# A change to a kernel

A Trainium2 kernel in raw Bass. Each change is traced through the code before it is run; then its result is given, and at the end why.

## The inputs

The reference program's inputs, by name, type and shape:

~~~text
L0_attn_x: float32 [8, 256, 128]
L0_attn_Wqkv: float32 [128, 384]
L0_attn_bqkv: float32 [384]
L0_attn_Wout: float32 [128, 128]
L0_attn_bout: float32 [128]
L0_attn_omega: float32 [2, 16, 8, 32]
L0_attn_quad_nodes: float32 [2]
L0_attn_quad_weights: float32 [2]
L0_ffn_wqkv: float32 [2, 128, 1536]
L0_ffn_q_scale: float32 [2, 64]
L0_ffn_k_scale: float32 [2, 64]
L0_ffn_wo: float32 [2, 512, 128]
L0_ffn_ln_g: float32 [2, 128]
L0_ffn_ln_b: float32 [2, 128]
L0_ffn_w1: float32 [2, 128, 682]
L0_ffn_b1: float32 [2, 682]
L0_ffn_w2: float32 [2, 341, 128]
L0_ffn_b2: float32 [2, 128]
~~~

## The kernel

This version passes the check below. Parts that the changes do not touch are left out, as marked.

~~~python
from contextlib import ExitStack
import concourse.bass as bass
import numpy as np
from concourse import mybir
P = 128
F32 = mybir.dt.float32
BF16 = mybir.dt.bfloat16
ALU = mybir.AluOpType
ACT = mybir.ActivationFunctionType
AXX = mybir.AxisListType.X
BATCH, SEQ, CH = 8, 256, 128
TILES = BATCH * SEQ // P
UPS = SEQ // P
DEPTH = 2
A_HEADS, A_DIM, A_M, A_R = 16, 8, 32, 2
A_FEAT = A_R * A_M
PAIRS = A_HEADS // 2
QUAD = 32
GH = P // QUAD
GROUPS = A_HEADS // GH
CLIP = 20.0
HEADS, DIM, WIN = 8, 64, 64
INNER = HEADS * DIM
HP = HEADS // 2
QK_SCALE = -8.0
KEYS = 2 * WIN
VCOL = DIM + 1
MASKED = 1e30
HID = CH * 4 * 2 // 3
HCH = -(-HID // P)
HLAST = HID - (HCH - 1) * P
EPS = 1e-5
def shape_constants():
# ... lines 34 to 36 left out
    freqs = t[:, None] * inv_freq[None, :]
    base = ((half + np.float32(0.4 * DIM)) / np.float32(1.4 * DIM)).astype(np.float32)
    power = (t - SEQ // 2) / np.float32(WIN // 2)
    scale = base[None, :] ** power[:, None]
    cos, sin = np.cos(freqs), np.sin(freqs)
    cos, sin = np.concatenate([cos, cos], 1), np.concatenate([-sin, sin], 1)
    scale = np.concatenate([scale, scale], 1)
    rot = np.stack([np.stack([cos * scale * QK_SCALE, cos / scale], 1),
                    np.stack([sin * scale * QK_SCALE, sin / scale], 1)], 0)
    rot = rot.reshape(2, UPS, P, 2, DIM).transpose(0, 2, 1, 3, 4).astype(np.float32)
    q = np.arange(WIN)[:, None] + WIN
    k = np.arange(KEYS)[None, :]
    seen = (k <= q) & (q <= k + WIN)
    mask = np.where(seen, 0.0, MASKED)
    first = np.where(seen & (k >= WIN), 0.0, MASKED)
    masks = np.stack([np.concatenate([first, mask]), np.concatenate([mask, mask])], 1)
    s = np.arange(P)
    causal = (s[:, None] <= s[None, :]).astype(np.float32)
    owner = (s[:, None] // A_DIM == np.arange(A_HEADS)[None, :]).astype(np.float32)
    node = ((s[:, None] // A_M) % A_R == np.arange(A_R)[None, :]).astype(np.float32)
    return {
        "c_rot_cos": np.ascontiguousarray(rot[0]), "c_rot_sin": np.ascontiguousarray(rot[1]),
        "c_masks": masks.astype(np.float32), "c_ident": np.eye(P, dtype=np.float32),
        "c_causal": causal, "c_owner": owner, "c_node": node,
    }
def build(nc, x, Wqkv, bqkv, Wout, bout, omega, nodes, weights, wqkv, q_scale, k_scale, wo, ln_g, ln_b,
          w1, b1, w2, b2, c_rot_cos, c_rot_sin, c_masks, c_ident, c_causal, c_owner, c_node, out):
    with ExitStack() as ctx:
        def sb(name, shape, dt=F32):
            return ctx.enter_context(nc.sbuf_tensor(name, shape, dt))
        def sem(name):
            return ctx.enter_context(nc.semaphore(name))
# ... lines 69 to 78 left out
        masks = sb("masks", [P, 2, 4, KEYS], BF16)
# ... lines 80 to 116 left out
        a_y = sb("a_y", [P, UPS, CH])
        b_wqkv = sb("b_wqkv", [P, 3 * INNER])
        b_wo = sb("b_wo", [P, HP, CH])
        qk_scale = sb("qk_scale", [P, DEPTH, 2, DIM])
        t_cos = sb("t_cos", [P, DEPTH * UPS, 2, DIM])
        t_sin = sb("t_sin", [P, DEPTH * UPS, 2, DIM])
        hT = sb("hT", [P, WIN + SEQ + 1])
        b_x = sb("b_x", [P, CH])
        b_sq = sb("b_sq", [P, 2 * INNER])
        b_ss = sb("b_ss", [P, 2 * HEADS])
        b_rn = sb("b_rn", [P, 2 * HEADS])
        b_qk_rot = sb("b_qk_rot", [P, 2 * INNER])
        b_ra = sb("b_ra", [P, 2 * INNER])
        b_rb = sb("b_rb", [P, 2 * INNER])
        b_qT = sb("b_qT", [P, HP, P])
        b_kz = sb("b_kz", [P, HP, 2, WIN + SEQ])
        b_v = sb("b_v", [P, 2, 2, HEADS, VCOL])
        b_mx = sb("b_mx", [P, HEADS])
        b_p = sb("b_p", [P, HEADS, KEYS])
        b_pT = sb("b_pT", [P, HEADS, P])
        b_rs = sb("b_rs", [P, HEADS])
        b_o = sb("b_o", [P, HEADS, DIM])
        b_oT = sb("b_oT", [P, HP, P])
        c_w1 = sb("c_w1", [P, 2, HCH * P])
        c_w2 = sb("c_w2", [P, HCH, CH])
        c_b1 = sb("c_b1", [P, 2, HCH])
# ... lines 143 to 157 left out
        wide = [ctx.enter_context(nc.psum_tensor(f"wide{i}", [P, 1024], F32)) for i in range(3)]
        bank = [ctx.enter_context(nc.psum_tensor(f"bank{i}", [P, 512], F32)) for i in range(2)]
# ... lines 160 to 166 left out
        zeroed = sem("zeroed")
# ... lines 168 to 216 left out
        mx_ready = sem("mx_ready")
        rs_ready = sem("rs_ready")
        bx_ready = sem("bx_ready")
        hT_ps = sem("hT_ps")
        hT_sb = sem("hT_sb")
        qk_ps = sem("qk_ps")
        sq_sb = sem("sq_sb")
        v_ps = sem("v_ps")
        v_sb = sem("v_sb")
        rot_ready = sem("rot_ready")
        qkT_ps = sem("qkT_ps")
        qT_sb = sem("qT_sb")
        kz_sb = sem("kz_sb")
        s_ps = sem("s_ps")
        p_exp = sem("p_exp")
        pT_ps = sem("pT_ps")
        pT_sb = sem("pT_sb")
        o_ps = sem("o_ps")
        o_ready = sem("o_ready")
# ... lines 236 to 256 left out
        f_normed = sem("f_normed")
        f_ready = sem("f_ready")
        FIRST_LOADS = 6
        X_LOADS = 2
        CONST_LOADS = 10 + 2 * DEPTH
        ATTN_LOADS = 2
        FFN_LOADS = 13
        TABLE_OPS = 3 * UPS * DEPTH
        ZEROED = 5
        B_SET = ZEROED + 1
        PARTS = 4
        STEPS_B = TILES
        STEPS_C = BATCH
        block = ctx.enter_context(nc.Block())
        def xt(buf, b, u=0, n=1):
            return buf[:, bass.ds(b * UPS + u, n), :]
        def flat(t):
            return t.rearrange("p a c -> p (a c)")
        def one(buf, b, u):
            return flat(xt(buf, b, u))
        @block.sync
        def _(sp):
# ... lines 279 to 295 left out
            for l in range(DEPTH):
                if l:
                    sp.wait_ge(wo_ps, l * STEPS_B)
                sp.dma_start(b_wqkv[:], wqkv[l]).then_inc(attn_w_loaded, 16)
                sp.dma_start(b_wo[:], wo[l].rearrange("(k p) n -> p k n", p=P)).then_inc(attn_w_loaded, 16)
                if l:
# ... lines 302 to 305 left out
                else:
                    sp.wait_ge(zeroed, ZEROED)
                for g in range(2):
                    sp.dma_start(c_w1[:, g, 0:HID], w1[l][:, g * HID:(g + 1) * HID]).then_inc(ffn_w_loaded, 16)
                    for c in range(HCH):
                        n = P if c < HCH - 1 else HLAST
                        at = g * HID + c * P
                        sp.dma_start(c_b1[0:n, g, c:c + 1], b1[l][at:at + n].unsqueeze(1)).then_inc(ffn_w_loaded, 16)
                sp.dma_start(c_w2[:, 0:HCH - 1, :],
                             w2[l][0:(HCH - 1) * P].rearrange("(k p) n -> p k n", p=P)).then_inc(ffn_w_loaded, 16)
# ... lines 316 to 326 left out
        def _(pool):
            G = nc.gpsimd
# ... lines 329 to 331 left out
            def inverse_root(out, x):
                shape = list(out.shape)
                G.tensor_tensor(x, x, power[:, 2:3].broadcast_to(shape), ALU.add)
                pool.drain()
                return G.tensor_tensor(out, x, power[:, 0:1].broadcast_to(shape), ALU.pow)
            def copied(out, x, b):
                if isinstance(b, int):
                    return G.tensor_tensor(out, x, power[:, 3:4].unsqueeze(2).broadcast_to(list(out.shape)), ALU.add)
                return G.tensor_copy(out, x)
            def inverse_norm(out, x):
                G.tensor_tensor(out, x, power[:, 0:1].broadcast_to(list(out.shape)), ALU.pow)
                pool.drain()
                return G.tensor_scalar(out, out, 1e12, None, ALU.min)
            def a_rstds(i, g):
                pool.wait_ge(a_var[i], g + 1)
                inverse_root(rstd[:, i], st2[:, i, :, 1]).then_inc(a_rstd[i], 1)
            def a_head_norms(g):
                pool.wait_ge(a_ss_ready, g + 1)
                inverse_norm(a_rn[:], a_ss[:]).then_inc(a_rn_ready, 1)
            def a_step(g, front, back, back2):
                if back2:
                    a_rstds(1, g - 2)
                if front:
                    a_head_norms(g + 1)
                if back:
                    a_rstds(0, g - 1)
            def x_rstds(i, tiles):
                pool.wait_ge(x_var, i + 1)
                inverse_root(x_rstd[:, tiles], x_st2[:, tiles, 1]).then_inc(x_rstd_ready, 1)
# ... lines 361 to 363 left out
            x_rstds(0, slice(0, UPS))
            for buf in (a_kz, a_vz):
                G.memset(buf[:], 0.0).then_inc(a_zeroed, 1)
            pool.wait_ge(a_zeroed, 2)
            G.memset(a_vz[:, :, :, A_DIM:A_DIM + 1], 1.0).then_inc(a_zeroed, 1)
            x_rstds(1, slice(UPS, TILES))
            a_head_norms(0)
            for buf in (c_w1, c_w2, c_b1, hT, b_kz):
                G.memset(buf[:], 0.0).then_inc(zeroed, 1)
            G.memset(b_v[:], 1.0).then_inc(zeroed, 1)
            pool.wait_ge(const_loaded, CONST_LOADS * 16)
            for l in range(DEPTH):
                for u in range(UPS):
                    at = l * UPS + u
                    G.tensor_tensor(t_cos[:, at], rot_cos[:, u], qk_scale[:, l], ALU.mult).then_inc(tables_ready, 1)
                    for half in range(2):
                        here = slice(half * DIM // 2, (half + 1) * DIM // 2)
                        there = slice((1 - half) * DIM // 2, (2 - half) * DIM // 2)
                        G.tensor_tensor(t_sin[:, at, :, here], rot_sin[:, u, :, here],
                                        qk_scale[:, l, :, there], ALU.mult).then_inc(tables_ready, 1)
            a_step(0, True, False, False)
# ... lines 385 to 392 left out
                def taken(m, b, u):
                    pool.wait_ge(hT_ps, m)
                    copied(b_x[:].unsqueeze(1), xt(xc, b, u), b).then_inc(bx_ready, 1)
                def head_norms(m):
                    pool.wait_ge(b_ss_ready, m + 1)
                    inverse_norm(b_rn[:], b_ss[:]).then_inc(b_rn_ready, 1)
# ... lines 399 to 409 left out
                def stream_out(b):
                    copied(c_x[:], xt(xc, b, 0, UPS), b).then_inc(cx_ready, 1)
                    pool.drain()
                    G.tensor_tensor(xt(xc, b, 0, UPS), c_x[:], c_b2[:].unsqueeze(1).broadcast_to([P, UPS, CH]),
                                    ALU.add).then_inc(xb_ready, 1)
                def rstds(m):
                    pool.wait_ge(c_var, m + 1)
                    inverse_root(c_rstd[:], c_st2[:, :, 1]).then_inc(c_rstd_ready, 1)
                def c_read(m):
                    pool.wait_ge(fT_ps, m)
                    pool.wait_ge(xb_ready, m)
# ... lines 421 to 446 left out
        def _(act):
            def copy(dst, src):
                return nc.scalar.activation(dst, src, ACT.Copy)
            def same(dst, src):
                return nc.scalar.activation(dst, src, ACT.Identity)
            act.wait_ge(quad_logs_in, 1)
            nc.scalar.activation(quad_t[:, 1], quad_t[:, 0], ACT.Ln).then_inc(quad_logs, 1)
            def a_squares(g):
                act.wait_ge(aqk_sb, (g + 1) * UPS)
                nc.scalar.activation(a_sq[:], a_qk[:], ACT.Square).then_inc(asq_sb, 1)
            def a_qkT_out(g):
                act.wait_ge(aqkT_ps, g + 1)
                copy(a_qkT[:], bank[0][:].rearrange("p (a t) -> p a t", a=2)).then_inc(aqkT_sb, 1)
            def a_pair_exp(g, p):
                act.wait_ge(feat_ps, g * PAIRS + p + 1)
                at = p % 2 * 512
                nc.scalar.activation(a_exp[:, p % 2], wide[0][:, at:at + 512].rearrange("p (a t) -> p a t", a=2),
                                     ACT.Exp, bias=feat_bias[:, 0:1]).then_inc(feat_exp, 1)
            def a_pair_off(g, p):
                act.wait_ge(aS_ps, g * PAIRS + p + 1)
                copy(a_S[:, p % 4, :, SEQ:SEQ + P],
                     wide[1][:, 512:512 + SEQ].rearrange("p (h t) -> p h t", t=P)).then_inc(aS_off, 1)
            def a_values(g):
                for u in range(UPS):
                    copy(a_vz[:, u, :, 0:A_DIM],
                         a_v[:, u].rearrange("p (h d) -> p h d", d=A_DIM)).then_inc(vz_ready, 1)
            def a_step(g, front, pairs, back):
                for k in range(PAIRS):
                    if k == 0 and front:
                        copy(xnT[:], xt(xnT_all, g + 1, 0, UPS)).then_inc(xnT_sb, 1)
                    if k == 0 and back or k > 0 and pairs:
                        a_pair_off(g, k - 1)
                    if k == 6 and back:
                        act.wait_ge(ao2_ps, g)
                        copy(a_oT2[:], bank[1][:, 0:SEQ]).then_inc(ao2_sb, 1)
                    if k < PAIRS - 1 and pairs:
                        a_pair_exp(g, k + 1)
# ... lines 484 to 487 left out
                    if k == 2 and back:
                        act.wait_ge(av_done, g)
                        if pairs:
                            act.wait_ge(av_sb, (g + 1) * UPS)
                            a_values(g)
                        copy(a_oT[:], wide[2][:].rearrange("p (g t) -> p g t", t=SEQ)).then_inc(aoT_sb, 1)
                    if k == 6 and front:
                        a_qkT_out(g + 1)
            act.wait_ge(xnT_ps, 1)
            copy(xnT[:], bank[0][:, 0:SEQ].rearrange("p (u t) -> p u t", u=UPS)).then_inc(xnT_sb, 1)
            a_squares(0)
            for i, (lo, hi) in enumerate(((UPS, UPS + 8), (UPS + 8, TILES))):
# ... lines 500 to 511 left out
            a_step(0, True, True, False)
            act.wait_ge(zeroed, B_SET)
            with act.Fori(1, BATCH - 1) as g:
                a_step(g, True, True, True)
            a_step(BATCH - 1, False, True, True)
            a_step(BATCH, False, False, True)
            with act.Fori(0, DEPTH) as l:
                def b_shifted(m, u):
                    act.wait_ge(hT_ps, m + 1)
                    at = WIN + u * P
                    copy(hT[0:64, at:at + P], bank[0][0:64, 0:P]).then_inc(hT_sb, 1)
                    copy(hT[64:P, at + 1:at + 1 + P], bank[0][64:P, 0:P]).then_inc(hT_sb, 1)
                def b_squares(m):
                    for a in range(2):
                        here = slice(a * INNER, (a + 1) * INNER)
                        act.wait_ge(qk_ps, m * 2 + 1 + a)
                        nc.scalar.activation(b_sq[:, here], wide[1][:, here], ACT.Square).then_inc(sq_sb, 1)
                def b_values(m, u):
                    act.wait_ge(v_ps, m + 1)
                    copy(b_v[:, u, :, :, 0:DIM],
                         wide[2][:].rearrange("p (w h d) -> p w h d", w=2, h=HEADS)).then_inc(v_sb, 1)
                def b_queries_keys(m, u):
                    act.wait_ge(qkT_ps, m + 1)
                    each = wide[0][:].rearrange("p (a k t) -> p a k t", a=2, t=P)
                    copy(b_qT[:], each[:, 0]).then_inc(qT_sb, 1)
                    at = WIN + u * P
                    copy(b_kz[0:DIM, :, 0, at:at + P], each[0:DIM, 1]).then_inc(kz_sb, 1)
                def b_exp(m, half):
                    if half == 0:
                        act.wait_ge(mx_ready, m + 1)
                    for h in range(half * HEADS // 2, (half + 1) * HEADS // 2):
                        last = nc.scalar.activation(b_p[:, h], wide[0][:, h * KEYS:(h + 1) * KEYS], ACT.Exp,
                                                    bias=b_mx[:, h:h + 1], scale=-1.0)
                    last.then_inc(p_exp, 1)
                def b_step(m, u, ahead1, ahead2):
                    b_exp(m, 0)
                    b_exp(m, 1)
                    if ahead2:
                        b_shifted(m + 2, u)
                    if ahead1:
                        b_values(m + 1, 1 - u)
                    act.wait_ge(pT_ps, m + 1)
                    copy(b_pT[:, 0:HEADS // 2],
                         wide[0][:, 0:512].rearrange("p (h t) -> p h t", t=P)).then_inc(pT_sb, 1)
                    if ahead2:
                        b_squares(m + 2)
                    if ahead1:
                        b_queries_keys(m + 1, 1 - u)
                    act.wait_ge(oT_ps, m + 1)
                    copy(b_oT[:], bank[0][:].rearrange("p (k t) -> p k t", t=P)).then_inc(oT_sb, 1)
                m0 = l * STEPS_B
                b_shifted(m0, 0)
                b_squares(m0)
                b_values(m0, 0)
                b_shifted(m0 + 1, 1)
                b_squares(m0 + 1)
                b_queries_keys(m0, 0)
                with act.Fori(0, BATCH - 1) as b:
# ... lines 570 to 573 left out
                def c_shifted(m):
                    act.wait_ge(fT_ps, m + 1)
                    same(hT[0:64, WIN:WIN + SEQ], wide[2][0:64, 512:512 + SEQ]).then_inc(fT_sb, 1)
                    same(hT[64:P, WIN + 1:WIN + 1 + SEQ], wide[2][64:P, 512:512 + SEQ]).then_inc(fT_sb, 1)
                def c_gelus(m, first):
                    act.wait_ge(w1_gate_ps, m + 1)
                    if not first:
                        act.wait_ge(act_ready, m * HCH)
                    for c in range(HCH):
                        last = nc.scalar.activation(c_gelu[:, c], wide[1][:, c * SEQ:(c + 1) * SEQ], ACT.Gelu,
                                                    bias=c_b1[:, 1, c:c + 1])
                    last.then_inc(gelu_sb, 1)
                def c_affine(m):
                    act.wait_ge(fhnT_ps, m + 1)
                    nc.scalar.activation(c_hT[:], bank[0][:, 0:SEQ], ACT.Identity, bias=c_lb[:],
                                         scale=c_lg[:]).then_inc(fhnT_sb, 1)
                def c_step(m, ahead, first=False):
                    if ahead >= 3:
                        c_shifted(m + 3)
                    if ahead >= 1:
                        c_gelus(m + 1, first)
                    if ahead >= 2:
                        c_affine(m + 2)
# ... lines 597 to 607 left out
        def _(dve):
            V = nc.vector
            def mult(out, a, b):
                return V.tensor_tensor(out, a, b, ALU.mult)
            def stats(tiles, st6, st2, own=True):
                if own:
                    dve.drain()
                for i, t in enumerate(tiles):
                    V.bn_stats(st6[:, i], t)
                dve.drain()
                for i in range(len(tiles)):
                    last = V.bn_aggr(st2[:, i], st6[:, i])
                return last
            def normalised(out, t, i, st2, rstd):
                return V.tensor_scalar(out, t, st2[:, i, 0:1], rstd[:, i:i + 1], ALU.subtract, ALU.mult)
            def then(ins):
                ins.then_inc(prep_dve, 1)
                prep_count[0] += 1
                dve.wait_ge(prep_dve, prep_count[0])
# ... lines 627 to 633 left out
            def x_normalised(i):
                return normalised(xn[:, i], x1[:, i], i, x_st2, x_rstd)
            def a_biased_qk(g):
                dve.wait_ge(aqkv_ps, g + 1)
                for u in range(UPS):
                    V.tensor_tensor(a_qk[:, u], bank[u][:, 0:2 * CH], a_bqkv[:, 0:2 * CH], ALU.add).then_inc(aqk_sb, 1)
            def a_biased_v(g, first=False):
                if not first:
                    dve.wait_ge(vz_ready, g * UPS)
                for u in range(UPS):
                    V.tensor_tensor(a_v[:, u], bank[u][:, 2 * CH:3 * CH], a_bqkv[:, 2 * CH:3 * CH],
                                    ALU.add).then_inc(av_sb, 1)
            def a_squared_norms(g):
                dve.wait_ge(asq_sb, g + 1)
                V.tensor_reduce(out=a_ss[:], in_=a_sq[:].rearrange("p u (h d) -> p (u h) d", d=A_DIM),
                                axis=AXX, op=ALU.add).then_inc(a_ss_ready, 1)
            def a_normalised(g):
                dve.wait_ge(a_rn_ready, g + 1)
                dve.wait_ge(aqk_sb, (g + 1) * UPS)
                for u in range(UPS):
                    r = a_rn[:, u * 2 * A_HEADS:(u + 1) * 2 * A_HEADS].unsqueeze(2)
                    mult(a_qkn[:, u].rearrange("p (h d) -> p h d", d=A_DIM),
                         a_qk[:, u].rearrange("p (h d) -> p h d", d=A_DIM),
                         r.broadcast_to([P, 2 * A_HEADS, A_DIM])).then_inc(aqkn_ready, 1)
            def a_pair_clip(g, p):
                dve.wait_ge(feat_exp, g * PAIRS + p + 1)
                V.tensor_scalar(a_qf[:, p % 2], a_exp[:, p % 2, 0], feat_ends[:, 0:1], feat_ends[:, 1:2],
                                ALU.max, ALU.min).then_inc(feat_clip, 1)
                for hh in range(2):
                    rows = slice(64 * hh, 64 * hh + 64)
                    V.tensor_scalar(a_kz[rows, p % 2, hh], a_exp[rows, p % 2, 1], feat_ends[rows, 0:1],
                                    feat_ends[rows, 1:2], ALU.max, ALU.min).then_inc(feat_clip, 1)
            def a_pair_diag(g, p):
                dve.wait_ge(aS_ps, g * PAIRS + p + 1)
                mult(a_S[:, p % 4, :, 0:SEQ].rearrange("p h (a t) -> p h a t", t=P),
                     wide[1][:, 0:512].rearrange("p (h a t) -> p h a t", h=2, t=P),
                     causal[:].unsqueeze(1).unsqueeze(1).broadcast_to([P, 2, 2, P])).then_inc(aS_diag, 1)
# ... lines 671 to 683 left out
            def a_projected(g):
                dve.wait_ge(ay_ps, g + 1)
                V.tensor_tensor(a_y[:], bank[1][:, 0:SEQ].rearrange("p (u c) -> p u c", u=UPS),
                                a_bout[:].unsqueeze(1).broadcast_to([P, UPS, CH]), ALU.add)
                stats([a_y[:, u] for u in range(UPS)], st6[:, 0], st2[:, 0]).then_inc(a_var[0], 1)
            def a_residual(g):
                dve.wait_ge(a_rstd[0], g + 1)
                for u in range(UPS):
                    normalised(a_y[:, u], a_y[:, u], u, st2[:, 0], rstd[:, 0])
                dve.drain()
                V.tensor_tensor(xt(x1, g, 0, UPS), xt(x1, g, 0, UPS), a_y[:], ALU.add)
                stats([one(x1, g, u) for u in range(UPS)], st6[:, 1], st2[:, 1]).then_inc(a_var[1], 1)
            def a_input2(g):
                dve.wait_ge(a_rstd[1], g + 1)
                for u in range(UPS):
                    ins = normalised(one(xc, g, u), one(x1, g, u), u, st2[:, 1], rstd[:, 1])
                ins.then_inc(xc_ready, 1)
# ... lines 701 to 735 left out
            dve.wait_ge(const_loaded, CONST_LOADS * 16)
            V.tensor_copy(masks[:], masks_f[:].unsqueeze(2).broadcast_to([P, 2, 4, KEYS])).then_inc(masks_ready, 1)
            V.tensor_copy(ident_bf[:], ident[:]).then_inc(masks_ready, 1)
            dve.wait_ge(root_ready, 1)
# ... lines 740 to 767 left out
            with dve.Fori(0, DEPTH) as l:
                each = "p (a h d) -> p a h d"
                halves = "p (a h b d) -> p a h b d"
                def table(t, u):
                    return t[:, bass.ds(l * UPS + u, 1)].rearrange("p o a d -> p (o a) d")
                def b_cosine(m, u, first=False):
                    if not first:
                        dve.wait_ge(rot_ready, m)
                    for a in range(2):
                        dve.wait_ge(sq_sb, m * 2 + 1 + a)
                        here = slice(a * INNER, (a + 1) * INNER)
                        mult(b_ra[:, here].rearrange("p (h d) -> p h d", d=DIM),
                             wide[1][:, here].rearrange("p (h d) -> p h d", d=DIM),
                             table(t_cos, u)[:, a].unsqueeze(1).broadcast_to([P, HEADS, DIM])).then_inc(rot_a, 1)
                def b_sine(m, u):
                    src = wide[1][:].rearrange(halves, a=2, h=HEADS, b=2)
                    dst = b_rb[:].rearrange(halves, a=2, h=HEADS, b=2)
                    for half in range(2):
                        sin = table(t_sin, u)[:, :, half * DIM // 2:(half + 1) * DIM // 2]
                        mult(dst[:, :, :, half, :], src[:, :, :, 1 - half, :],
                             sin.unsqueeze(2).broadcast_to([P, 2, HEADS, DIM // 2])).then_inc(rot_a, 1)
                def b_squared_norms(m):
                    V.tensor_reduce(out=b_ss[:], in_=b_sq[:].rearrange("p (h d) -> p h d", d=DIM),
                                    axis=AXX, op=ALU.add).then_inc(b_ss_ready, 1)
                def b_rotated(m):
                    dve.wait_ge(rot_a, m * 4 + 4)
                    V.tensor_tensor(b_ra[:], b_ra[:], b_rb[:], ALU.add).then_inc(rot_sum, 1)
                def b_normalised(m):
                    dve.wait_ge(rot_sum, m + 1)
                    dve.wait_ge(b_rn_ready, m + 1)
                    mult(b_qk_rot[:].rearrange("p (h d) -> p h d", d=DIM), b_ra[:].rearrange("p (h d) -> p h d", d=DIM),
                         b_rn[:].unsqueeze(2).broadcast_to([P, 2 * HEADS, DIM])).then_inc(rot_ready, 1)
                def b_odd_keys(m, u):
                    dve.wait_ge(qkT_ps, m + 1)
                    at = WIN + u * P
                    V.tensor_copy(b_kz[DIM:P, :, 1, at:at + P],
                                  wide[0][DIM:P, 512:1024].rearrange("p (k t) -> p k t", t=P)).then_inc(kz_sb, 1)
                def b_maximum(m):
                    dve.wait_ge(s_ps, m + 1)
                    V.tensor_reduce(out=b_mx[:], in_=wide[0][:].rearrange("p (h j) -> p h j", j=KEYS),
                                    axis=AXX, op=ALU.min).then_inc(mx_ready, 1)
                def b_weighted(m):
                    dve.wait_ge(o_ps, m + 1)
                    o_v = wide[2][:].rearrange("p (g c) -> p g c", c=512)[:, :, 0:4 * VCOL]
                    o_v = o_v.rearrange("p g (h d) -> p g h d", d=VCOL)
                    rs = b_rs[:].rearrange("p (g h) -> p g h", g=2).unsqueeze(3)
                    V.reciprocal(rs, o_v[:, :, :, DIM:VCOL]).then_inc(rs_ready, 1)
                    dve.wait_ge(rs_ready, m + 1)
                    mult(b_o[:].rearrange("p (g h) d -> p g h d", g=2), o_v[:, :, :, 0:DIM],
                         rs.broadcast_to([P, 2, HEADS // 2, DIM])).then_inc(o_ready, 1)
                def b_step(m, b, u, ahead1, ahead2):
                    dve.wait_ge(pT_ps, m + 1)
                    V.tensor_copy(b_pT[:, HEADS // 2:HEADS],
                                  wide[0][:, 512:1024].rearrange("p (h t) -> p h t", t=P)).then_inc(pT_sb, 1)
                    if ahead2:
                        b_cosine(m + 2, u)
                    if ahead1:
                        b_odd_keys(m + 1, 1 - u)
                    if ahead2:
                        b_squared_norms(m + 2)
                    b_weighted(m)
                    if ahead2:
                        b_sine(m + 2, u)
                    if ahead1:
                        b_maximum(m + 1)
                    if ahead2:
                        b_rotated(m + 2)
                    dve.wait_ge(wo_ps, m + 1)
                    V.tensor_tensor(one(xc, b, u), one(xc, b, u), bank[1][:, 0:CH],
                                    ALU.add).then_inc(attn_added, 1)
                    if ahead2:
                        b_normalised(m + 2)
# ... lines 840 to 856 left out
                def c_stats(m):
                    dve.wait_ge(fh_ps, m + 1)
                    stats(tiles, c_st6, c_st2, own=False).then_inc(c_var, 1)
                def c_normalised(m):
                    dve.wait_ge(c_rstd_ready, m + 1)
                    for u in range(UPS):
                        normalised(c_hn[:, u], tiles[u], u, c_st2, c_rstd).then_inc(fhn_ready, 1)
                def c_gated(m):
                    dve.wait_ge(w1_ps, m + 1)
                    dve.wait_ge(gelu_sb, m + 1)
                    for c in range(HCH):
                        V.scalar_tensor_tensor(out=c_act[:, c], in0=wide[0][:, c * SEQ:(c + 1) * SEQ],
                                               scalar=c_b1[:, 0, c:c + 1], in1=c_gelu[:, c],
                                               op0=ALU.add, op1=ALU.mult).then_inc(act_ready, 1)
                def c_added(m, b):
                    dve.wait_ge(xb_ready, m + 1)
                    V.tensor_tensor(xt(xc, b, 0, UPS), xt(xc, b, 0, UPS),
                                    wide[2][:, 0:SEQ].rearrange("p (u c) -> p u c", u=UPS),
                                    ALU.add).then_inc(xc_ready, 1)
                def c_step(m, b, ahead, first=False):
                    if ahead >= 2:
                        c_normalised(m + 2)
                    if ahead >= 3:
                        c_stats(m + 3)
                    if not first:
                        dve.wait_ge(w2_ps, m + 1)
                    if ahead >= 1:
                        c_gated(m + 1)
                    if not first:
                        c_added(m, b)
# ... lines 887 to 908 left out
        def _(pe):
            T = nc.tensor
            def x_turned(tiles, where, at):
                for i in tiles:
                    pe.wait_ge(xn_ready, i + 1)
                    last = T.transpose(where[:, (i - at) * P:(i - at + 1) * P], xn[:, i], ident[:])
                return last
            def a_qkv(g):
                pe.wait_ge(xnT_sb, g + 1)
                for u in range(UPS):
                    last = T.matmul(bank[u][:, 0:3 * CH], xnT[:, u], a_wqkv[:], start=True, stop=True)
                last.then_inc(aqkv_ps, 1)
            def a_qk_turned(g):
                pe.wait_ge(aqkn_ready, (g + 1) * UPS)
                for a in range(2):
                    for u in range(UPS):
                        last = T.transpose(bank[0][:, a * SEQ + u * P:a * SEQ + (u + 1) * P],
                                           a_qkn[:, u, a * CH:(a + 1) * CH], ident[:])
                last.then_inc(aqkT_ps, 1)
            def a_pair_feat(g, p):
                half = p % 2 * 512
                T.matmul(wide[0][:, half:half + 512], omega_pad[:, 2 * p:2 * p + 2, :].rearrange("p a f -> p (a f)"),
                         a_qkT[:].rearrange("p a t -> p (a t)"), start=True, stop=True).then_inc(feat_ps, 1)
            def a_pair_scores(g, p):
                pe.wait_ge(feat_clip, g * (3 * PAIRS) + 3 * p + 3)
                if not (p == 0 and isinstance(g, int) and g == 0):
                    pe.wait_ge(aS_diag, g * PAIRS + p)
                    pe.wait_ge(aS_off, g * PAIRS + p)
                for hh in range(2):
                    for keys, queries, at in ((1, 1, hh * SEQ), (0, 0, hh * SEQ + P), (0, 1, 512 + hh * P)):
                        last = T.matmul(wide[1][:, at:at + P], a_kz[:, p % 2, hh, keys * P:(keys + 1) * P],
                                        a_qf[:, p % 2, queries * P:(queries + 1) * P], start=True, stop=True)
                last.then_inc(aS_ps, 1)
            def a_values(g, grp):
                pe.wait_ge(aS_diag, g * PAIRS + 2 * grp + 2)
                pe.wait_ge(aS_off, g * PAIRS + 2 * grp + 2)
                for keys in range(UPS):
                    for j in range(GH):
                        p, hh = 2 * grp + j // 2, j % 2
                        weights = a_S[:, p % 4, hh, P:P + SEQ] if keys == 0 else a_S[:, p % 4, hh, 0:P]
                        last = T.matmul(wide[2][j * QUAD:(j + 1) * QUAD, grp * SEQ + keys * P:(grp + 1) * SEQ],
                                        a_vz[:, keys, grp * GH + j], weights,
                                        start=keys == 0, stop=keys == UPS - 1)
                if grp == GROUPS - 1:
                    last.then_inc(av_done, 1)
            def a_turned_back(g):
                pe.wait_ge(aoT_sb, g + 1)
                for u in range(UPS):
                    for grp in range(GROUPS):
                        last = T.transpose(bank[u][:, grp * P:(grp + 1) * P], a_oT[:, grp, u * P:(u + 1) * P],
                                           ident[:])
                last.then_inc(ao_ps, 1)
# ... lines 961 to 1013 left out
            with pe.Fori(0, DEPTH) as l:
                def b_stream(m):
                    pe.wait_ge(bx_ready, m + 1)
                    T.transpose(bank[0][:, 0:P], b_x[:], ident[:]).then_inc(hT_ps, 1)
                def b_qk(m, u, first=False):
                    pe.wait_ge(hT_sb, m * 2 + 2)
                    if not first:
                        pe.wait_ge(rot_a, m * 4)
                    at = WIN + u * P
                    for a in range(2):
                        T.matmul(wide[1][:, a * INNER:(a + 1) * INNER], hT[:, at:at + P],
                                 b_wqkv[:, a * INNER:(a + 1) * INNER], start=True, stop=True).then_inc(qk_ps, 1)
                def b_values(u):
                    for w in range(2):
                        at = u * P + w * WIN
                        last = T.matmul(wide[2][:, w * INNER:(w + 1) * INNER], hT[:, at:at + KEYS],
                                        b_wqkv[:, 2 * INNER:3 * INNER], start=True, stop=True)
                    last.then_inc(v_ps, 1)
                def b_turn(m):
                    pe.wait_ge(rot_ready, m + 1)
                    for c in range(2 * HP):
                        last = T.transpose(wide[0][:, c * P:(c + 1) * P], b_qk_rot[:, c * P:(c + 1) * P], ident[:])
                    last.then_inc(qkT_ps, 1)
                def b_scores(u):
                    kind = 0 if u == 0 else 1
                    for half in range(2):
                        T.matmul(wide[0][:, half * 512:half * 512 + 512], ident_bf[:],
                                 masks[:, kind].rearrange("p h j -> p (h j)"), start=True, stop=False)
                        for k in range(half * HP // 2, (half + 1) * HP // 2):
                            for w in range(2):
                                at = u * P + w * WIN
                                last = T.matmul(wide[0][w * WIN:(w + 1) * WIN, k * 2 * KEYS:(k + 1) * 2 * KEYS],
                                                b_qT[:, k, w * WIN:(w + 1) * WIN], b_kz[:, k, :, at:at + KEYS],
                                                start=False, stop=k % 2 == 1)
                    last.then_inc(s_ps, 1)
                def b_queries_keys_out(m):
                    pe.wait_ge(qT_sb, m + 1)
                    pe.wait_ge(kz_sb, m * 2 + 2)
                def b_step(m, u, ahead1, ahead2):
                    if ahead2:
                        b_stream(m + 2)
                    for half in range(2):
                        pe.wait_ge(p_exp, m * 2 + 1 + half)
                        for h in range(half * HEADS // 2, (half + 1) * HEADS // 2):
                            last = T.transpose(wide[0][:, h * P:(h + 1) * P], b_p[:, h], ident[:])
                    last.then_inc(pT_ps, 1)
                    if ahead2:
                        b_qk(m + 2, u)
                    pe.wait_ge(pT_sb, m * 2 + 2)
                    if ahead1:
                        b_turn(m + 1)
                    pe.wait_ge(v_sb, m + 2 if ahead1 else m + 1)
                    for h in range(HEADS):
                        for w in range(2):
                            at = h // 4 * 512 + h % 4 * VCOL
                            last = T.matmul(wide[2][w * WIN:(w + 1) * WIN, at:at + VCOL],
                                            b_pT[:, h, w * WIN:(w + 1) * WIN], b_v[:, u, w, h, :],
                                            start=True, stop=True)
                    last.then_inc(o_ps, 1)
                    if ahead1:
                        b_queries_keys_out(m + 1)
                        b_scores(1 - u)
                    pe.wait_ge(o_ready, m + 1)
                    for k in range(HP):
                        last = T.transpose(bank[0][:, k * P:(k + 1) * P],
                                           b_o[:, 2 * k:2 * k + 2].rearrange("p h d -> p (h d)"), ident[:])
                    last.then_inc(oT_ps, 1)
                    if ahead2:
                        b_values(u)
                    pe.wait_ge(oT_sb, m + 1)
                    for k in range(HP):
                        last = T.matmul(bank[1][:, 0:CH], b_oT[:, k], b_wo[:, k], start=k == 0, stop=k == HP - 1)
                    last.then_inc(wo_ps, 1)
                m0 = l * STEPS_B
                pe.wait_ge(attn_w_loaded, (l + 1) * (ATTN_LOADS * 16))
                b_stream(m0)
                b_qk(m0, 0, first=True)
                pe.wait_ge(xc_ready, (l + 1) * STEPS_C)
                b_values(0)
                b_stream(m0 + 1)
                b_qk(m0 + 1, 1)
                b_turn(m0)
                b_queries_keys_out(m0)
                b_scores(0)
                pe.wait_ge(v_sb, m0 + 1)
                b_values(1)
                with pe.Fori(0, BATCH - 1) as b:
                    for u in range(UPS):
                        b_step(m0 + b * UPS + u, u, True, True)
                b_step(m0 + TILES - 2, 0, True, False)
                b_step(m0 + TILES - 1, 1, False, False)
                def c_stream(m):
                    pe.wait_ge(cx_ready, m + 1)
                    for u in range(UPS):
                        last = T.transpose(wide[2][:, 512 + u * P:512 + (u + 1) * P], c_x[:, u], ident[:])
                    last.then_inc(fT_ps, 1)
                def c_back(m):
                    pe.wait_ge(fT_sb, m * 2 + 2)
                    for u in range(UPS):
                        at = WIN + u * P
                        last = T.transpose(bank[1][:, u * P:(u + 1) * P], hT[:, at:at + P], ident[:])
                    last.then_inc(fh_ps, 1)
                def c_normed(m):
                    pe.wait_ge(fhn_ready, (m + 1) * UPS)
                    for u in range(UPS):
                        last = T.transpose(bank[0][:, u * P:(u + 1) * P], c_hn[:, u], ident[:])
                    last.then_inc(fhnT_ps, 1)
                def c_hidden(m, g):
                    for c in range(HCH):
                        last = T.matmul(wide[g][:, c * SEQ:(c + 1) * SEQ], c_w1[:, g, c * P:(c + 1) * P],
                                        c_hT[:], start=True, stop=True)
                    last.then_inc(w1_gate_ps if g else w1_ps, 1)
                def c_step(m, ahead, first=False):
                    if ahead >= 1:
                        pe.wait_ge(fhnT_sb, m + 2)
# ... lines 1129 to 1164 left out
_INS = ['L0_attn_x', 'L0_attn_Wqkv', 'L0_attn_bqkv', 'L0_attn_Wout', 'L0_attn_bout', 'L0_attn_omega',
        'L0_attn_quad_nodes', 'L0_attn_quad_weights', 'L0_ffn_wqkv', 'L0_ffn_q_scale', 'L0_ffn_k_scale',
        'L0_ffn_wo', 'L0_ffn_ln_g', 'L0_ffn_ln_b', 'L0_ffn_w1', 'L0_ffn_b1', 'L0_ffn_w2', 'L0_ffn_b2']
def kernel(**inputs):
# ... lines 1169 to 1173 left out
    for name, a in [(n, inputs[n]) for n in _INS] + list(constants.items()):
        a = np.ascontiguousarray(a)
        arrays[name] = a
        args.append(nc.dram_tensor(name, a.shape, mybir.dt.from_np(a.dtype), kind="ExternalInput").ap())
    result = nc.dram_tensor("result", (BATCH, SEQ, CH), F32, kind="ExternalOutput").ap()
# ... lines 1179 to 1182 left out
~~~

## The check

Each version is built for the chip and then run in the instruction-level simulator with its race detector on. The run must end, and the outputs must be finite and agree with the reference within bounds. A version can fail by a data race, a semaphore race, a deadlock, NaN or inf, wrong values, a read of memory that it has not written, or a refusal by the build. The simulator fills memory that was never written with NaN and refuses most reads of bytes that still belong to an earlier tile.

## Change 1, to the kernel above

~~~diff
--- before.py
+++ after.py
@@ -49,7 +49,8 @@
     seen = (k <= q) & (q <= k + WIN)
     mask = np.where(seen, 0.0, MASKED)
     first = np.where(seen & (k >= WIN), 0.0, MASKED)
-    masks = np.stack([np.concatenate([first, mask]), np.concatenate([mask, mask])], 1)
+    swap = np.roll(np.arange(KEYS), WIN)
+    masks = np.stack([np.concatenate([first[:, swap], mask]), np.concatenate([mask[:, swap], mask])], 1)
     s = np.arange(P)
     causal = (s[:, None] <= s[None, :]).astype(np.float32)
     owner = (s[:, None] // A_DIM == np.arange(A_HEADS)[None, :]).astype(np.float32)
@@ -129,8 +130,9 @@
         b_ra = sb("b_ra", [P, 2 * INNER])
         b_rb = sb("b_rb", [P, 2 * INNER])
         b_qT = sb("b_qT", [P, HP, P])
-        b_kz = sb("b_kz", [P, HP, 2, WIN + SEQ])
-        b_v = sb("b_v", [P, 2, 2, HEADS, VCOL])
+        b_kz = sb("b_kz", [P, HP, 2, 2, UPS, WIN])
+        b_v = sb("b_v", [P, UPS, HEADS, VCOL])
+        b_vb = sb("b_vb", [P, UPS, HEADS, VCOL])
         b_mx = sb("b_mx", [P, HEADS])
         b_p = sb("b_p", [P, HEADS, KEYS])
         b_pT = sb("b_pT", [P, HEADS, P])
@@ -263,7 +265,7 @@
         FFN_LOADS = 13
         TABLE_OPS = 3 * UPS * DEPTH
         ZEROED = 5
-        B_SET = ZEROED + 1
+        B_SET = ZEROED + 2
         PARTS = 4
         STEPS_B = TILES
         STEPS_C = BATCH
@@ -370,7 +372,8 @@
             a_head_norms(0)
             for buf in (c_w1, c_w2, c_b1, hT, b_kz):
                 G.memset(buf[:], 0.0).then_inc(zeroed, 1)
-            G.memset(b_v[:], 1.0).then_inc(zeroed, 1)
+            for buf in (b_v, b_vb):
+                G.memset(buf[:], 1.0).then_inc(zeroed, 1)
             pool.wait_ge(const_loaded, CONST_LOADS * 16)
             for l in range(DEPTH):
                 for u in range(UPS):
@@ -528,14 +531,17 @@
                         nc.scalar.activation(b_sq[:, here], wide[1][:, here], ACT.Square).then_inc(sq_sb, 1)
                 def b_values(m, u):
                     act.wait_ge(v_ps, m + 1)
-                    copy(b_v[:, u, :, :, 0:DIM],
-                         wide[2][:].rearrange("p (w h d) -> p w h d", w=2, h=HEADS)).then_inc(v_sb, 1)
+                    each = wide[2][:, 0:INNER].rearrange("p (h d) -> p h d", h=HEADS)
+                    copy(b_v[:, u, :, 0:DIM], each).then_inc(v_sb, 1)
+                    copy(b_vb[0:WIN, u, :, 0:DIM], each[0:WIN]).then_inc(v_sb, 1)
+                def b_values_before(u):
+                    copy(b_vb[WIN:P, 1 - u, :, 0:DIM], b_v[WIN:P, u, :, 0:DIM])
                 def b_queries_keys(m, u):
                     act.wait_ge(qkT_ps, m + 1)
                     each = wide[0][:].rearrange("p (a k t) -> p a k t", a=2, t=P)
                     copy(b_qT[:], each[:, 0]).then_inc(qT_sb, 1)
-                    at = WIN + u * P
-                    copy(b_kz[0:DIM, :, 0, at:at + P], each[0:DIM, 1]).then_inc(kz_sb, 1)
+                    copy(b_kz[0:DIM, :, 0, :, u, :],
+                         each[0:DIM, 1].rearrange("p k (w t) -> p k w t", t=WIN)).then_inc(kz_sb, 1)
                 def b_exp(m, half):
                     if half == 0:
                         act.wait_ge(mx_ready, m + 1)
@@ -551,12 +557,12 @@
                     if ahead1:
                         b_values(m + 1, 1 - u)
                     act.wait_ge(pT_ps, m + 1)
-                    copy(b_pT[:, 0:HEADS // 2],
-                         wide[0][:, 0:512].rearrange("p (h t) -> p h t", t=P)).then_inc(pT_sb, 1)
+                    copy(b_pT[:], wide[0][:].rearrange("p (h t) -> p h t", t=P)).then_inc(pT_sb, 1)
                     if ahead2:
                         b_squares(m + 2)
                     if ahead1:
                         b_queries_keys(m + 1, 1 - u)
+                    b_values_before(u)
                     act.wait_ge(oT_ps, m + 1)
                     copy(b_oT[:], bank[0][:].rearrange("p (k t) -> p k t", t=P)).then_inc(oT_sb, 1)
                 m0 = l * STEPS_B
@@ -799,9 +805,8 @@
                          b_rn[:].unsqueeze(2).broadcast_to([P, 2 * HEADS, DIM])).then_inc(rot_ready, 1)
                 def b_odd_keys(m, u):
                     dve.wait_ge(qkT_ps, m + 1)
-                    at = WIN + u * P
-                    V.tensor_copy(b_kz[DIM:P, :, 1, at:at + P],
-                                  wide[0][DIM:P, 512:1024].rearrange("p (k t) -> p k t", t=P)).then_inc(kz_sb, 1)
+                    V.tensor_copy(b_kz[DIM:P, :, 1, :, u, :], wide[0][DIM:P, 512:1024].rearrange(
+                        "p (k w t) -> p k w t", w=2, t=WIN)).then_inc(kz_sb, 1)
                 def b_maximum(m):
                     dve.wait_ge(s_ps, m + 1)
                     V.tensor_reduce(out=b_mx[:], in_=wide[0][:].rearrange("p (h j) -> p h j", j=KEYS),
@@ -816,9 +821,6 @@
                     mult(b_o[:].rearrange("p (g h) d -> p g h d", g=2), o_v[:, :, :, 0:DIM],
                          rs.broadcast_to([P, 2, HEADS // 2, DIM])).then_inc(o_ready, 1)
                 def b_step(m, b, u, ahead1, ahead2):
-                    dve.wait_ge(pT_ps, m + 1)
-                    V.tensor_copy(b_pT[:, HEADS // 2:HEADS],
-                                  wide[0][:, 512:1024].rearrange("p (h t) -> p h t", t=P)).then_inc(pT_sb, 1)
                     if ahead2:
                         b_cosine(m + 2, u)
                     if ahead1:
@@ -1024,11 +1026,9 @@
                         T.matmul(wide[1][:, a * INNER:(a + 1) * INNER], hT[:, at:at + P],
                                  b_wqkv[:, a * INNER:(a + 1) * INNER], start=True, stop=True).then_inc(qk_ps, 1)
                 def b_values(u):
-                    for w in range(2):
-                        at = u * P + w * WIN
-                        last = T.matmul(wide[2][:, w * INNER:(w + 1) * INNER], hT[:, at:at + KEYS],
-                                        b_wqkv[:, 2 * INNER:3 * INNER], start=True, stop=True)
-                    last.then_inc(v_ps, 1)
+                    at = WIN + u * P
+                    T.matmul(wide[2][:, 0:INNER], hT[:, at:at + P], b_wqkv[:, 2 * INNER:3 * INNER],
+                             start=True, stop=True).then_inc(v_ps, 1)
                 def b_turn(m):
                     pe.wait_ge(rot_ready, m + 1)
                     for c in range(2 * HP):
@@ -1040,11 +1040,14 @@
                         T.matmul(wide[0][:, half * 512:half * 512 + 512], ident_bf[:],
                                  masks[:, kind].rearrange("p h j -> p (h j)"), start=True, stop=False)
                         for k in range(half * HP // 2, (half + 1) * HP // 2):
-                            for w in range(2):
-                                at = u * P + w * WIN
-                                last = T.matmul(wide[0][w * WIN:(w + 1) * WIN, k * 2 * KEYS:(k + 1) * 2 * KEYS],
-                                                b_qT[:, k, w * WIN:(w + 1) * WIN], b_kz[:, k, :, at:at + KEYS],
-                                                start=False, stop=k % 2 == 1)
+                            out_k = wide[0][:, k * 2 * KEYS:(k + 1) * 2 * KEYS]
+                            out_k = out_k.rearrange("p (h c t) -> p h c t", h=2, t=WIN)
+                            for c in range(2):
+                                for w in range(2):
+                                    keys = b_kz[:, k, :, c, 1 - u if c > w else u, :]
+                                    last = T.matmul(out_k[w * WIN:(w + 1) * WIN, :, c, :],
+                                                    b_qT[:, k, w * WIN:(w + 1) * WIN], keys,
+                                                    start=False, stop=k % 2 == 1 and c == 1)
                     last.then_inc(s_ps, 1)
                 def b_queries_keys_out(m):
                     pe.wait_ge(qT_sb, m + 1)
@@ -1059,15 +1062,15 @@
                     last.then_inc(pT_ps, 1)
                     if ahead2:
                         b_qk(m + 2, u)
-                    pe.wait_ge(pT_sb, m * 2 + 2)
+                    pe.wait_ge(pT_sb, m + 1)
                     if ahead1:
                         b_turn(m + 1)
-                    pe.wait_ge(v_sb, m + 2 if ahead1 else m + 1)
+                    pe.wait_ge(v_sb, m * 2 + 4 if ahead1 else m * 2 + 2)
                     for h in range(HEADS):
                         for w in range(2):
                             at = h // 4 * 512 + h % 4 * VCOL
                             last = T.matmul(wide[2][w * WIN:(w + 1) * WIN, at:at + VCOL],
-                                            b_pT[:, h, w * WIN:(w + 1) * WIN], b_v[:, u, w, h, :],
+                                            b_pT[:, h, w * WIN:(w + 1) * WIN], (b_vb, b_v)[w][:, u, h, :],
                                             start=True, stop=True)
                     last.then_inc(o_ps, 1)
                     if ahead1:
@@ -1095,7 +1098,7 @@
                 b_turn(m0)
                 b_queries_keys_out(m0)
                 b_scores(0)
-                pe.wait_ge(v_sb, m0 + 1)
+                pe.wait_ge(v_sb, m0 * 2 + 2)
                 b_values(1)
                 with pe.Fori(0, BATCH - 1) as b:
                     for u in range(UPS):
~~~

### Trace

1. The hunks, in the diff's order.
- `masks`: both window-0 blocks have their key columns rolled by 64.
- `b_kz` becomes `[P, HP, 2, 2, UPS, WIN]`, `b_v` becomes `[P, UPS, HEADS, VCOL]`, and `b_vb` is new.
- `B_SET` becomes 7; Pool memsets `b_v` and `b_vb`.
- ACT: `b_values` makes two copies with two `v_sb` increments; `b_values_before` is new, with no semaphore; `b_queries_keys` uses the new indices; the `b_pT` copy covers both banks of `wide[0]`.
- DVE: `b_odd_keys` uses the new indices; the `pT_ps` wait and the half copy of `b_pT` are removed.
- PE: `b_values` is one matmul; `b_scores` has a c/w loop; the `pT_sb` and `v_sb` waits are recounted; the values matmul picks `(b_vb, b_v)[w]`.

2. Do the mask columns match the new score columns? `keys = b_kz[:, k, :, c, 1 - u if c > w else u, :]`. For w=0, c=0 is the tile's own first window and c=1 is the other tile's second window, so the columns read [own, previous]. `np.roll(arange(128), 64)` gives 64..127, 0..63, which puts own first. For w=1 both windows come from tile u in natural order, and that mask is not rolled. They match.

3. Do the value rows match? For w=0, `b_vb[:, u]` holds own first-window rows in 0:64 (`copy(b_vb[0:WIN, u...`) and, in 64:128, what `b_values_before` took from `b_v[WIN:P]` of the other tile. For w=1, `b_v[:, u]` is the tile in order. The ones column comes from the memsets, and the copies touch only `0:DIM`. The previous window of a batch's first tile is now the preceding batch's data (or the 1.0 fill at m=0) instead of projections of zeros. `first` puts 1e30 there, so the exponential gives 0 times a finite value.

4. Does one projection per tile see the same `hT` columns? `at = WIN + u * P` with P columns is the key tile itself, and each key's projection depends only on its own column. `b_shifted` for a later tile 0 also rewrites column WIN+128 on rows 64:128, which tile 1 reads. Tile m+1's value matmul is issued at the end of PE step m-1. ACT's `b_shifted(m + 2, u)` waits for `hT_ps` from `b_stream(m + 2)` at the start of step m. The Trainium skill's tensor-engine page says MATMULs complete in program order, which closes this.

5. PSUM flags in `b_scores`. The identity matmul with `start=True` covers 512 columns on 128 partitions, so it clears the bank's bits and sets them all. Each later element gets one `start=False` addition. The output `out_k[w*64.., :, c, :]` is two runs of 64 at stride 128: 128 columns, matching a moving operand of [128, 2, 64]. All stay in one bank (k=1: columns 256..511). A strided output addresses only its own columns, and the disjoint columns do not disturb each other.

6. Counts. `v_sb` after `b_values(m)` is 2m+2. The prologue waits m0*2+2; step m with `ahead1` waits 2m+4, which is `b_values(m + 1)`; step 15 waits 32, which equals 2*15+2. `pT_sb` gains 1 per step, waited as m+1. `zeroed` is 5+2=7=`B_SET`, and SP's 5 still marks the first five memsets. For l=1, m starts at 16 and all the formulas continue.

7. Does PE read `b_vb[WIN:P]` before `b_values_before` lands, since that copy carries no increment? Step m writes half 1-u and PE reads it in step m+1. For m+1=15, `v_sb` >= 32 is already met by `b_values(15)` in ACT step 14, ahead of that step's `b_values_before(0)`, so `v_sb` does not close it. PE also waits `p_exp` >= 2*15+2, which comes from `b_exp(15, 1)`, later on the ACT queue. The skill calls ACT strict FIFO, and `b_exp` likewise signals four activations through `last`. That closes it. For m=0 the half is Pool's memset, ordered by `act.wait_ge(zeroed, B_SET)` before ACT's `v_sb` increments.

8. Is its source ready, given that a same-engine read after write on ACT needs a wait or an explicit drain? `b_v[:, u]` of tile m is written in ACT step m-1. PE in step m-1 waits 2(m-1)+4=2m+2 before its later work, and ACT's step m waits `pT_ps` >= m+1, which PE raises after that. For m=0 the prologue's `pe.wait_ge(v_sb, m0 * 2 + 2)` does the same. Closed by a semaphore chain.

9. Overwrites. Step m's `b_values_before` replaces `b_vb[WIN:P, 1-u]`, last read by PE in step m-1; ACT has waited `pT_ps` >= m+1, issued by PE after those reads. `b_values(m + 1)` waits a `v_ps` that PE raises after step m-1's value matmuls. Those are ordered.

10. The source `b_v[WIN:P, u]` is rewritten by ACT's `b_values(m + 2)` in step m+1. Usually `b_shifted` sits between and waits a `hT_ps` that PE raises after `oT_sb` of step m, hence after the read. At step 14 `ahead2` is false: `b_values(15, 1)` waits `v_ps` 16, raised before `oT_sb` 14. So the read in step 13 precedes that write by ACT's queue order alone, with the `b_oT` copy and eight exponentials between. An older read before a younger write on a strict FIFO engine is in order. `b_cosine` does wait on DVE's own `rot_ready` for a similar case, so some doubt remains.

11. What did the removed DVE wait protect? `b_cosine` keeps `sq_sb`, `b_odd_keys` keeps `qkT_ps`, and `b_maximum` keeps `s_ps`, which PE raises after `p_exp` of the previous tile. `b_weighted` keeps `o_ps`, and the previous `wo_ps` wait guards `b_o`. Nothing rested on `pT_ps` alone.

12. Banks. ACT now reads both banks of `wide[0]` for `b_pT`; PE writes there again only after `pT_sb`, and DVE next reads there after `qkT_ps`. In the key copies ACT reads bank 1 on rows 0:64 and DVE on 64:128, which are different quadrants. `wide[2]` bank 0 is refilled after `o_ready`, and the next values matmul waits for both `v_sb` increments.

13. Do `b_kz` tiles survive long enough? Scores of tile m+1 read tile m's second window. The slot of tile m is rewritten after `qkT_ps` of m+2, raised by PE after those scores. The zero halves stay as memset left them.

14. Space and operands. `b_kz` falls from 10240 to 8192 bytes per partition; `b_v` plus `b_vb` is 4160+4160=8320, as before. The largest strided operand has three free dimensions. The `b_kz` memset names five, but they are one contiguous run.

15. The forecast is a pass. The riskiest new access is the unsignalled `b_values_before`: `pe.wait_ge(p_exp, m * 2 + 1 + half)` closes its consumer, and ACT's queue order covers the step-14 overwrite. If anything fails, a data race there is the likeliest.

Verdict before the run: it passes the check (chance of passing: 73 in 100).

### Result

The version failed with a data race.

~~~text
RaceCondition: Single-core race (core 0)
WRITE(b_v) without proper synchronization with prior op READ(b_v) which is Activation instruction #465, but this WRITE is only synchronized with Activation instructions through #464.
Prior Instruction I-714 : ACT Activation out=[dt.float32@b_vb_set+66560:[[1040, 64], [65, 8], [1, 64]]] in=[dt.float32@b_v_set+67080:[[1040, 64], [65, 8], [1, 64]], 0, 1, 0] func=ActivationFunctionType.Copy 
Current Instruction I-733 : ACT Activation wait:S[v_ps]>=R[Activation_tmp_730] out=[dt.float32@b_v_set+520:[[1040, 128], [65, 8], [1, 64]]] in=[dt.float32@wide2_set:[[1024, 128], [1, 512]], 0, 1, 0] func=ActivationFunctionType.Copy  update:S[v_sb]++1
~~~

## Trying a fix

Step 10 found this. READ #465 (I-714) is step 13's `b_values_before(1)`, source offset 67080 = 64*1040+520; the write I-733 is `b_values(15, 1)` at 520. `v_ps` synchronizes only through #464. ACT must wait on `oT_sb`, raised by its next copy, at each rewrite.

~~~diff
--- before.py
+++ after.py
@@ -556,4 +556,5 @@
                         b_shifted(m + 2, u)
                     if ahead1:
+                        act.wait_ge(oT_sb, m)
                         b_values(m + 1, 1 - u)
                     act.wait_ge(pT_ps, m + 1)
~~~

After step m-1, `oT_sb` stands at m, and its last increment follows the `b_values_before` read on ACT's queue, so the wait covers #465. At m=0 it asks for nothing. Every counted increment precedes the wait on ACT and later ones follow it, so neither a deadlock nor a semaphore race arises. No space is added. The remaining risk is a second fault in layer 1 or in left-out lines, which looks small. Chance of passing: 88 in 100.

The patched version passed the check.

The pass confirms that waiting for `oT_sb >= m` orders the step-14 rewrite; the version was not run on a chip. The patch cures the fault. "at each rewrite" asks too much: with `ahead2`, `b_shifted` already waits for an `hT_ps` raised after the same `oT_sb` count, so only step 14 of each layer gains order. There ACT gives up starting `b_values` before its previous `b_oT` copy completes. The printed lines show no other place to mend. ACT's own calls of `b_step` are among the left-out lines; that step 14 runs there without `ahead2` is taken from PE's printed calls, and the offsets and instruction numbers in the message agree with it.

## Why change 1 failed

The deciding rule comes from the message: an activation's write must be synchronised with a prior activation's read of the same bytes, even on one engine. Before the change only PE read `b_v`, and ACT's `v_ps` wait followed PE's last reads of the half being rewritten. That wait does not cover the new ACT read, because PE does not wait for that read before it raises `v_ps`. Harm on a chip is unclear: the Trainium skill's PSUM page calls ScalarE's queue strict FIFO, but this overwrite was not tried there.

The trace in hindsight. Step 10 went wrong. It found the pair, noted that at step 14 "`ahead2` is false", and saw that `v_ps` 16 was "raised before `oT_sb` 14". It then closed the place with "An older read before a younger write on a strict FIFO engine is in order", so queue order was assumed to count as synchronisation.

The printed code argued against that. `b_cosine` has `dve.wait_ge(rot_ready, m)`, a wait on DVE's own increment before overwriting `b_ra`, which `b_normalised` had read. Step 10 cited this and left it as "some doubt". The patched version gives ACT the same kind of wait, on the increment of its own `b_oT` copy.

Step 15 named that access and a data race as the likeliest failure, yet let "ACT's queue order" close it. Step 7 stands: its consumer is ordered by a later signalled activation.

To carry over. When a change adds a read on an engine that later overwrites the same buffer, check every overwrite, those in peeled tail steps included, for a semaphore wait (or a drain, as in `stream_out`) that covers the read. The message shows that for this checker ACT's queue order alone does not.
